# A change to a kernel

A Trainium2 kernel in raw Bass. Each change is traced through the code before it is run; then its result is given, and at the end why.

## The inputs

From the reference program:

~~~python
kernel_name = 'mk_conv_seq_d4_conv_nchw256_r2_3ae6a3'
~~~

The reference program's inputs, by name, type and shape:

~~~text
x: float32 [4, 128, 96, 96]
L0_conv_mag_w: float32 [128, 128]
L0_conv_mag_b: float32 [128]
L0_conv_phase_w: float32 [256, 256]
L0_conv_phase_b: float32 [256]
L0_conv_mag_gamma: float32 [128]
L0_conv_mag_beta: float32 [128]
L0_conv_mag_mean: float32 [128]
L0_conv_mag_var: float32 [128]
L0_conv_phase_gamma: float32 [256]
L0_conv_phase_beta: float32 [256]
L0_conv_phase_mean: float32 [256]
L0_conv_phase_var: float32 [256]
L0_conv_alpha: float32 [1]
L1_conv_cv1_w: float32 [64, 128]
L1_conv_cv1_b: float32 [64]
L1_conv_scale_w: float32 [1, 64, 1, 1]
L1_conv_in_proj_w: float32 [128, 64]
L1_conv_conv_w: float32 [64, 1, 3, 3]
L1_conv_conv_b: float32 [64]
L1_conv_x_proj_w: float32 [4, 10, 64]
L1_conv_dt_w: float32 [4, 64, 8]
L1_conv_dt_b: float32 [4, 64]
L1_conv_A_logs: float32 [256, 1]
L1_conv_Ds: float32 [256]
L1_conv_ln_g: float32 [64]
L1_conv_ln_b: float32 [64]
L1_conv_out_proj_w: float32 [64, 64]
L1_conv_cv2_w: float32 [128, 64]
L1_conv_cv2_b: float32 [128]
L2_conv_cpe1_w: float32 [128, 1, 3, 3]
L2_conv_cpe1_b: float32 [128]
L2_conv_n1_g: float32 [128]
L2_conv_n1_b: float32 [128]
L2_conv_inproj_w: float32 [128, 128]
L2_conv_inproj_b: float32 [128]
L2_conv_actproj_w: float32 [128, 128]
L2_conv_actproj_b: float32 [128]
L2_conv_dwc_w: float32 [128, 1, 3, 3]
L2_conv_dwc_b: float32 [128]
L2_conv_qk_w: float32 [128, 256]
L2_conv_qk_b: float32 [256]
L2_conv_lepe_w: float32 [128, 1, 3, 3]
L2_conv_lepe_b: float32 [128]
L2_conv_outproj_w: float32 [128, 128]
L2_conv_outproj_b: float32 [128]
L2_conv_cpe2_w: float32 [128, 1, 3, 3]
L2_conv_cpe2_b: float32 [128]
L2_conv_n2_g: float32 [128]
L2_conv_n2_b: float32 [128]
L2_conv_fc1_w: float32 [128, 512]
L2_conv_fc1_b: float32 [512]
L2_conv_fc2_w: float32 [512, 128]
L2_conv_fc2_b: float32 [128]
L3_conv_weight: float32 [128, 128, 3, 3]
~~~

## The kernel

This version passes the check below. Parts that the changes do not touch are left out, as marked.

~~~python
from contextlib import ExitStack
import numpy as np
import concourse.bass as bass
from concourse import mybir
F32 = mybir.dt.float32
BF16 = mybir.dt.bfloat16
ACT = mybir.ActivationFunctionType
ALU = mybir.AluOpType
ds = bass.ds
P = 128
CM = 64
ROWS = 8
HALF = ROWS // 2
# ... lines 14 to 20 stand in the diff
TAPS = [(0, 0), (0, -1), (0, 1), (-1, 0), (1, 0), (-1, -1), (-1, 1), (1, -1), (1, 1)]
VECTOR_TAPS = (1, 2, 3, 4, 5, 6)
CHAIN = 1 + len(VECTOR_TAPS)
HOST_COLS = ["mag_b", "mag_gamma", "mag_beta", "mag_mean", "mag_var", "ph_b", "ph_gamma", "ph_beta", "ph_mean", "ph_var",
             "alpha", "l1_dtb0", "l1_dtb1", "l1_A0", "l1_A1", "l1_gb", "l1_scale", "l1_cb", "l1_cv1b", "cv2_b",
             "cpe1_b", "n1_g", "n1_b", "in_b", "act_b", "dwc_b", "q_b", "lepe_b", "out_b", "cpe2_b", "n2_g", "n2_b",
             "fc2_b", "fc1_b", "taps", "l1taps", "l1_D"]
CHIP_COLS = ["fc1_o", "mag_s", "mag_o", "mag_ns", "mag_no", "ph_s", "ph_o", "ph_ns", "ph_no", "nalpha", "xz_b",
             "in_o", "act_o", "q_bs", "q_b1", "q_nb", "w3_s", "spare", "zero", "one", "part", "eps", "tiny", "Dsum", "root", "root2"]
def tap_column(tap):
    return 3 * (tap[0] + 1) + tap[1] + 1
def pipelined(eng, count, stages, unrolled=False):
    deepest = max(lag for lag, _ in stages)
    def step(t, parity, whole):
        for lag, stage in stages:
            if whole or 0 <= t - lag < count:
                stage(t - lag, (parity - lag) % 2)
    start = min(deepest + 1, count)
    pairs = 0 if unrolled else (count - 1 - start) // 2
    for t in range(start):
        step(t, t % 2, False)
    if pairs >= 2:
        with eng.Fori(0, pairs, 1) as k:
            for u in range(2):
                step(2 * k + (start + u), (start + u) % 2, True)
        start += 2 * pairs
    for t in range(start, count + deepest):
        step(t, t % 2, False)
# ... lines 49 to 66 left out
def overlapped(eng, count, runs, static=()):
    def blocks(t):
        return [[t - start - lag for lag, _ in stages] for start, stages in runs]
    def active(t):
        found = []
        for n, bs in enumerate(blocks(t)):
            if any(0 <= b < count for b in bs):
                if n in static or not all(1 <= b <= count - 2 for b in bs):
                    return None
                found.append(n)
        return found
    stop = max(start + max(lag for lag, _ in stages) for start, stages in runs) + count
    t = 0
    while t < stop:
        inside, pairs = active(t), 0
        while inside and t + 2 * pairs + 1 < stop and active(t + 2 * pairs) == inside == active(t + 2 * pairs + 1):
            pairs += 1
        if pairs >= 2:
            with eng.Fori(0, pairs, 1) as k:
                for u in range(2):
                    for n in inside:
                        start, stages = runs[n]
                        for lag, stage in stages:
                            stage(2 * k + (t + u - start - lag), (t + u - start - lag) % 2)
            t += 2 * pairs
            continue
        for bs, (start, stages) in zip(blocks(t), runs):
            for b, (lag, stage) in zip(bs, stages):
                if 0 <= b < count:
                    stage(b, b % 2)
        t += 1
def build(nc, t, out):
    B, _, S, _ = t["x"].shape
    NB = S // ROWS
# ... lines 101 to 109 left out
    scratch = {c: nc.dram_tensor("scratch_" + c, [P, SP * SP], F32).ap() for c in ("cpe1", "dwc", "lepe")}
    def done(i, b):
        return i * NB + (b + (1 + CREDIT))
# ... lines 113 to 117 left out
    with ctx:
# ... lines 119 to 123 left out
        def pair(bank):
            return psum[:, bank:bank + 2, 0:HC]
# ... lines 126 to 128 left out
        R = [sb(f"region{k}", [P, REGION]) for k in range(4)]
        def padded(k):
            return R[k][:, 0:SP * SP].rearrange("p (h w) -> p h w", w=SP)
        def flat(k, b):
            return R[k][:, ds(BLK * b, BLK)]
        def prow(k, b, dh=0, dw=0, rows=ROWS, skip=0):
            return padded(k)[:, ds(ROWS * b + (1 + dh + skip), rows), 1 + dw:1 + dw + S]
        work = sb("work", [P, 6 * BLK + 2 * REP])
        def tile(n):
            return work[:, n * BLK:(n + 1) * BLK]
        def region_tile(k, n):
            return R[k][:, n * BLK:(n + 1) * BLK]
        def halves(ap):
            return ap.rearrange("p (a c) -> p a c", a=2)
# ... lines 143 to 163 left out
        convs = ("cpe1", "dwc", "lepe", "cpe2")
        shifted = {c: mat(c + "_shifted", 3 * P) for c in convs[:3]}
        w_in, w_act, w_q, w_out = mat("w_in"), mat("w_act"), mat("w_q"), mat("w_out")
# ... lines 167 to 185 left out
        def col(name, n=0, rows=slice(0, P)):
            return cols[rows, at[name] + n:at[name] + n + 1]
        def tap_weight(conv, tap):
            return col("taps", 9 * convs.index(conv) + tap_column(tap))
        def chain_tap(eng, i, conv, n, k, tile_of):
            def stage(b, p):
                tgt = by_row(tile_of(p))
                eng.wait_ge(tap_done[n - 1], tapped(i, b))
                eng.scalar_tensor_tensor(out=tgt, in0=prow(k, b, *TAPS[n]), scalar=tap_weight(conv, TAPS[n]), in1=tgt,
                                         op0=ALU.mult, op1=ALU.add).then_inc(tap_done[n], 1)
# ... lines 196 to 236 left out
        e1 = {k: signal(f"e1_{k}", o) for k, o in (
            ("centre", "a"), ("conv", "p"), ("t", "v"), ("yc", "p"), ("sq", "a"), ("var", "p"), ("log", "a"), ("rstd", "a"), ("tn", "v"))}
        e2_centre = signal("e2_centre", "a")
        e2_in = signal("e2_in", "p")
        e2_mm = signal("e2_mm", "p")
        e2_ti = signal("e2_ti", "v")
        e2_act = signal("e2_act", "a")
        e2_conv = signal("e2_conv", "p")
        e2_sum = signal("e2_sum", "v")
        e2_v = signal("e2_v", "a")
# ... lines 247 to 375 left out
        def by_row(ap):
            return ap.rearrange("p (r w) -> p r w", w=S)
        def is_first(b):
            return isinstance(b, int) and b == 0
        def following(b):
            return b if isinstance(b, int) and b == NB - 1 else b + 1
# ... lines 382 to 412 left out
        def scanned(eng, i, sweep, key, b, back):
            if sweep == 1 and isinstance(b, int) and b < back:
# ... lines 415 to 421 left out
        def _(sp):
# ... lines 423 to 431 left out
            def load_x(i):
                def stage(b, p):
                    if isinstance(b, int) and b < 2:
                        if not isinstance(i, int):
# ... lines 436 to 447 left out
            def middle(i):
                def load_tok_table(b, p):
                    if is_first(b):
                        sp.wait_ge(e2_sum, done(i, (8 * BLK - 1) // SP // ROWS + 1))
# ... lines 452 to 456 left out
                def stored_rows(b):
                    return ds(ROWS * SP * b, (ROWS + 2 if isinstance(b, int) and b == NB - 1 else ROWS) * SP)
# ... lines 459 to 463 left out
                def rows_landed(stored, b, p):
                    if not (isinstance(b, int) and b == NB - 1):
                        sp.wait_ge(stored[1 - p], landed(i, b + 1, 1 - p))
                        sp.sem_inc(rows_seen, 1)
                def stored_before(stored, b, p):
                    if not (isinstance(b, int) and b < 2):
# ... lines 470 to 475 left out
                def load_x_shifted(b, p):
                    rows_landed(x_stored, b, p)
                    sp.wait_ge(e1["conv"], done(i, b - 2))
                    fetch_shifted("cpe1", b, p, x_shifted[p])
                def store_ti(b, p):
# ... lines 481 to 485 left out
                    sp.dma_start(scratch["dwc"][:, stored_rows(b)], R[3][:, stored_rows(b)]).then_inc(ti_stored[p], 16)
                def load_ti_shifted(b, p):
                    rows_landed(ti_stored, b, p)
                    if b < 2:
                        sp.wait_ge(e1["conv"], done(i, NB - 2 + b))
                        sp.sem_inc(rows_seen, 1)
                    sp.wait_ge(e2_conv, done(i, b - 2))
                    fetch_shifted("dwc", b, p, ti_shifted[p])
                def store_v(b, p):
                    sp.wait_ge(e2_v, done(i, b))
                    sp.dma_start(scratch["lepe"][:, stored_rows(b)], R[0][:, stored_rows(b)]).then_inc(v_stored, 16)
                def load_shifted(b, p):
                    if is_first(b):
                        sp.wait_ge(e2_conv, done(i, NB - 1))
# ... lines 500 to 534 left out
        def _(g):
            credit(g, "g")
            g.wait_ge(ready, 1)
            def middle(i):
# ... lines 539 to 549 left out
                def du(sweep, b, p):
# ... lines 551 to 553 left out
                    g.tensor_tensor(tile(2 + p), tile(p), flat(2, sweep_block(sweep, b)), ALU.mult).then_inc(c["du"], 1)
                def add_y(sweep, b, p):
# ... lines 556 to 558 left out
                    y = flat(3, sweep_block(sweep, b))
                    g.wait_ge(c["hc"], done(i, b))
                    g.tensor_tensor(y, y, tile(4 + p), ALU.add).then_inc(c["y"], 1)
                chained(g, NB, [(2, add_y), (0, du)])
                def gate(b, p):
                    g.wait_ge(d_norm, done(i, b))
                    g.tensor_tensor(flat(1, b)[0:CM], tile(2 + p)[CM:P], flat(1, b)[CM:P], ALU.mult).then_inc(d_gate, 1)
# ... lines 566 to 575 left out
                def ta(b, p):
                    g.wait_ge(f2_lepe, done(i, b))
                    g.tensor_tensor(tile(2 + p), tile(2 + p), flat(2, b), ALU.mult).then_inc(f2_ta, 1)
# ... lines 579 to 584 left out
        def _(a):
# ... lines 586 to 588 left out
            a.activation(col("root"), col("mag_var"), ACT.Sqrt, bias=col("eps"))
            a.activation(col("root2"), col("ph_var"), ACT.Sqrt, bias=col("eps"))
# ... lines 591 to 595 left out
            def relus(i):
                def stage(b, p):
# ... lines 598 to 600 left out
                    a.activation(low_pos[p], low, ACT.Relu, bias=col("mag_o"), scale=col("mag_s"))
                    a.activation(low_neg[p], low, ACT.Relu, bias=col("mag_no"), scale=col("mag_ns"))
                    a.activation(halves(hs_pos[p]), pair(0), ACT.Relu, bias=col("ph_o"), scale=col("ph_s"))
                    a.activation(halves(hs_neg[p]), pair(0), ACT.Relu, bias=col("ph_no"), scale=col("ph_ns"))\
                        .then_inc(l0_relu, 1)
                return stage
            def silu_z(i):
                def stage(b, p):
# ... lines 609 to 611 left out
                    for half, up in ((slice(0, CM), 0), (slice(CM, P), 1)):
                        a.activation(pad_rows(3, b, half, up=up), rows_of(pair(3))[0:CM], ACT.Identity,
                                     bias=col("xz_b", rows=slice(0, CM)))
                    a.activation(halves(flat(1, b)[CM:P]), pair(3)[CM:P], ACT.Silu, bias=col("xz_b", rows=slice(CM, P)))\
                        .then_inc(a_act, 1)
                return stage
            def scale_out(i, bank):
                def stage(b, p):
                    a.wait_ge(h_mm, done(i, b))
                    a.wait_ge(h_store[p], landed(i, b, p))
                    a.activation(halves(tile(p)), pair(bank(p)), ACT.Copy, scale=col("w3_s")).then_inc(h_scale, 1)
                return stage
            def conv_run(i):
                def silu_u(b, p):
                    a.wait_ge(b_mm, done(i, b))
                    a.activation(halves(flat(2, b)[0:CM]), pair(2 * p)[0:CM], ACT.Silu, bias=col("l1_cb", rows=slice(0, CM)))
                    turned = R[2][CM:P, 0:N].rearrange("p (w h) -> p h w", h=S)[:, ds(ROWS * b, ROWS), :]
                    a.activation(turned.rearrange("p (a r) w -> p a r w", a=2), rows_of(pair(2 * p))[CM:P], ACT.Silu,
                                 bias=col("l1_cb", rows=slice(CM, P))).then_inc(b_act, 1)
                return [(3, silu_u)]
            def middle(i, following_runs):
                def soft(sweep, b, p):
# ... lines 634 to 637 left out
                    a.activation(halves(tile(p)), pair(2 * p), ACT.Abs, bias=col(f"l1_dtb{sweep}")).then_inc(c["abs"], 1)
                    a.wait_ge(c["abs"], done(i, b))
                    a.activation(tile(p), tile(p), ACT.Exp, scale=-1.0).then_inc(c["exp"], 1)
                    a.activation(pair(2 * p), pair(2 * p), ACT.Relu, bias=col(f"l1_dtb{sweep}")).then_inc(c["relu"], 1)
                    a.wait_ge(c["exp"], done(i, b))
                    a.activation(tile(p), tile(p), ACT.Ln, bias=col("one")).then_inc(c["log"], 1)
                def decay(sweep, b, p):
                    c = c_sets[sweep]
                    a.wait_ge(c["step"], done(i, b))
                    if sweep == 0 or is_first(b) or (isinstance(b, int) and b == 1):
# ... lines 648 to 653 left out
                def turned(b, p):
                    a.wait_ge(d_yc, done(i, b - 2))
                    y = R[3][CM:P, 0:N].rearrange("p (w h) -> p h w", h=S)[:, ds(ROWS * b, ROWS), :]
                    a.activation(by_row(tile(4 + p))[CM:P], y, ACT.Copy).then_inc(d_turned, 1)
                def squares(b, p):
                    a.wait_ge(d_yc, done(i, b))
                    a.wait_ge(d_norm, done(i, b - 2))
                    a.activation(halves(tile(p)), pair(2 * p), ACT.Square).then_inc(d_sq, 1)
                def root(b, p):
                    a.wait_ge(d_var, done(i, b))
                    a.activation(halves(tile(p)), pair(4), ACT.Ln, bias=col("eps")).then_inc(d_log, 1)
                    a.wait_ge(d_log, done(i, b))
                    a.activation(tile(p), tile(p), ACT.Exp, scale=-0.5).then_inc(d_rstd, 1)
                a.preload_act_table_set("natural_log_exp_and_others")
                all_done(a, i, c_sets[1]["y"])
                norm_run = [(0, turned), (2, root), (1, squares)]
                def first_tap(b, p):
                    a.wait_ge(g_t, done(i, b - 2))
                    a.wait_ge(f2_t2, done(i, following(b)))
                    a.activation(by_row(chain_tile(p)), prow(1, b), ACT.Identity, scale=tap_weight("cpe2", TAPS[0]),
                                 bias=col("cpe2_b")).then_inc(tap_done[0], 1)
                def squares(b, p):
                    if is_first(b):
                        a.wait_ge(d_gate, done(i, NB - 1))
                    a.wait_ge(e1["yc"], done(i, b))
                    a.wait_ge(e1["tn"], done(i, b - 2))
                    a.activation(halves(tile(2 + p)), pair(2 + 2 * p), ACT.Square).then_inc(e1["sq"], 1)
                def root(b, p):
                    a.wait_ge(e1["var"], done(i, b))
                    a.activation(halves(tile(2 + p)), pair(6), ACT.Ln, bias=col("eps")).then_inc(e1["log"], 1)
                    a.wait_ge(e1["log"], done(i, b))
                    a.activation(tile(2 + p), tile(2 + p), ACT.Exp, scale=-0.5).then_inc(e1["rstd"], 1)
                def cpe1_centre(b, p):
                    if isinstance(b, int) and b < 2:
                        a.wait_ge(d_norm, done(i, NB - 2 + b))
                    a.wait_ge(d_out, done(i, b))
                    a.wait_ge(e1["t"], done(i, b - 2))
                    a.activation(by_row(tile(p)), prow(0, b), ACT.Identity, scale=tap_weight("cpe1", TAPS[0]),
                                 bias=col("cpe1_b")).then_inc(e1["centre"], 1)
# ... lines 693 to 699 stand in the diff
                def dwc_centre(b, p):
                    if is_first(b):
                        a.wait_ge(borders, i * 5 + 4)
                    a.wait_ge(e2_ti, done(i, b))
# ... lines 704 to 710 stand in the diff
                    a.activation(by_row(region_tile(3, p)), prow(0, b), ACT.Copy).then_inc(f1_stage, 1)
                def key_exp(b, p):
                    kin = token_psum(p)
                    if isinstance(b, int) and b < 2:
                        a.wait_ge(e2_v, done(i, NB - 2 + b))
                    a.wait_ge(f1_bias, done(i, b))
                    a.wait_ge(f1_kv, done(i, b - 2))
                    a.activation(tile(2 + p), tile(p), ACT.Relu, scale=-1.0).then_inc(f1_min, 1)
# ... lines 719 to 725 stand in the diff
                    a.wait_ge(f2_phi, done(i, b - 2))
                    for j in range(2):
                        last = a.activation(region_tile(3, 8 + p)[:, HC * j:HC * (j + 1)], psum[:, QUERY + j, 0:HC], ACT.Relu,
                                            scale=-1.0, bias=col("q_nb", j))
                    last.then_inc(f2_min, 1)
                    a.wait_ge(f2_min, done(i, b))
                    a.activation(region_tile(3, 8 + p), region_tile(3, 8 + p), ACT.Exp, scale=-1.0).then_inc(f2_exp, 1)
                def next_query_exp(b, p):
                    if not (isinstance(b, int) and b == NB - 1):
                        query_exp(b + 1, 1 - p)
                def reciprocal(b, p):
                    a.wait_ge(f2_den, done(i, b))
                    a.activation(pair(2), pair(2), ACT.Ln, bias=col("tiny")).then_inc(f2_log, 1)
                    a.wait_ge(f2_log, done(i, b))
                    a.activation(pair(2), pair(2), ACT.Exp, scale=-1.0).then_inc(f2_z, 1)
                query_exp(0, 0)
                all_done(a, i, f1_kv)
                a.preload_act_table_set("natural_log_exp_and_others")
                def lepe_centre(b, p):
                    a.wait_ge(f2_lepe, done(i, b - 2))
                    a.activation(by_row(tile(4 + p)), prow(0, b), ACT.Identity, scale=tap_weight("lepe", TAPS[0]),
                                 bias=col("lepe_b")).then_inc(f2_centre, 1)
                pipelined(a, NB, [(2, lepe_centre), (0, next_query_exp), (0, reciprocal)])
                def g_squares(b, p):
                    a.wait_ge(g_yc, done(i, b))
                    a.wait_ge(g_tn, done(i, b - 2))
                    a.activation(halves(tile(2 + p)), pair(2), ACT.Square).then_inc(g_sq, 1)
                def g_root(b, p):
                    a.preload_act_table_set("natural_log_exp_and_others")
                    a.wait_ge(g_var, done(i, b))
                    a.activation(halves(tile(2 + p)), pair(6), ACT.Ln, bias=col("eps")).then_inc(g_log, 1)
                    a.wait_ge(g_log, done(i, b))
                    a.activation(tile(2 + p), tile(2 + p), ACT.Exp, scale=-0.5).then_inc(g_rstd, 1)
                def gelu(j):
                    def stage(b, p):
                        a.wait_ge(g_fc1, steps(i, b, 4, 4 * CREDIT + j + 1))
                        a.activation(halves(tile(4 + j)), pair(0), ACT.Gelu, bias=col("fc1_o", j)).then_inc(g_gelu, 1)
                    return stage
                def sign(b, p):
                    a.wait_ge(g_x3, done(i, b))
                    a.activation(signs()[:, ds(ROWS * b + 1, ROWS), 1:1 + S],
                                 flat(3, b).rearrange("p (r w) -> p r w", w=S), ACT.Sign).then_inc(g_sign, 1)
# ... lines 768 to 770 left out
                overlapped(a, NB, [(0, mlp)] + following_runs)
            overlapped(a, NB, [(0, [(3, silu_z(0)), (0, relus(0))]), (NB, conv_run(0))])
# ... lines 773 to 778 left out
        def _(pe):
# ... lines 780 to 798 left out
            def product(bank, terms):
                for s in range(2):
                    for n, (weights, moving) in enumerate(terms):
                        last = pe.matmul(psum[:, bank + s, 0:HC], weights[:, :], moving(s),
                                         start=(n == 0), stop=(n == len(terms) - 1))
                return last
            def flat_rows(k, b):
                return lambda s: R[k][:, ds(BLK * b + HC * s, HC)]
            def image_rows(k, b, dh=0, dw=0):
                return lambda s: prow(k, b, dh, dw, rows=HALF, skip=HALF * s)
            def static(ap):
                return lambda s: ap[:, HC * s:HC * (s + 1)]
            def shifted_taps(conv, bank, p, fresh):
                rows = shifted_rows(p).rearrange("p (j r w) -> p j r w", j=4, w=SP)
                for dw in range(3):
                    for j in range(4):
                        for s in range(2):
                            c0, half = P * dw + 32 * j, slice(CM * s, CM * s + CM)
                            last = pe.matmul(psum[32 * j:32 * j + 32, bank + s, 0:HC], shifted[conv][half, c0:c0 + 32],
                                             rows[half, j, :, dw:dw + S], start=(fresh and dw == 0), stop=(dw == 2))
                return last
            def l0(i):
                def stage(b, p):
                    pe.wait_ge(l0_high, done(i, b))
                    pe.wait_ge(l0_relu, done(i, b - 1))
                    product(0, [(ph_a, lambda s: high[p][:, 1 + HALF * s:1 + HALF * (s + 1), :]),
# ... lines 825 to 828 left out
            def xz(i):
                def stage(b, p):
                    pe.wait_ge(l0_out, done(i, b))
                    pe.wait_ge(a_act, done(i, b - 1))
                    product(3, [(w_xz, image_rows(0, b))]).then_inc(a_mm, 1)
# ... lines 834 to 849 left out
            def conv_run(i):
                def l1_conv(b, p):
                    if isinstance(b, int) and b < 2:
# ... lines 853 to 866 left out
            def middle(i, following_runs):
                def dt(sweep, b, p):
                    scanned(pe, i, sweep, "step", b, 2)
                    product(2 * p, [(w_dt[sweep], flat_rows(2, sweep_block(sweep, b)))]).then_inc(c_sets[sweep]["dt"], 1)
                def bc(sweep, b, p):
                    c = c_sets[sweep]
                    scanned(pe, i, sweep, "h", b, 1)
                    whole = flat(2, sweep_block(sweep, b))
# ... lines 875 to 878 left out
                    product(6, [(w_C[sweep], flat_rows(2, sweep_block(sweep, b)))]).then_inc(c["C"], 1)
                all_done(pe, i, b_act)
                chained(pe, NB, [(3, bc), (0, dt)])
                def yc(b, p):
# ... lines 883 to 885 left out
                    product(2 * p, [(cen64, static(tile(4 + p)))]).then_inc(d_yc, 1)
                def var(b, p):
                    pe.wait_ge(d_sq, done(i, b))
                    pe.wait_ge(d_log, done(i, b - 1))
                    product(4, [(avg128, static(tile(p)))]).then_inc(d_var, 1)
                def l1_out(b, p):
                    pe.wait_ge(d_gate, done(i, b))
                    pe.wait_ge(d_out, done(i, b - 1))
                    product(6, [(w_l1out, flat_rows(1, b))]).then_inc(d_mm, 1)
                norm_run = [(4, l1_out), (2, var), (1, yc)]
                def convolve(b, p):
                    if is_first(b):
                        pe.wait_ge(d_norm, done(i, NB - 2))
                    pe.wait_ge(e1["t"], done(i, b - 1))
                    pe.wait_ge(x_shifted[p], i * (32 * NB) + (b * 32 + (64 - 32 * p)))
                    pe.sem_inc(shift_begun, 1)
                    shifted_taps("cpe1", 0, p, True).then_inc(e1["conv"], 1)
                def centre(b, p):
                    pe.wait_ge(e1["t"], done(i, b))
                    pe.wait_ge(e1["tn"], done(i, b - 2))
                    product(2 + 2 * p, [(cen128, image_rows(1, b))]).then_inc(e1["yc"], 1)
                def var(b, p):
                    if is_first(b):
                        pe.wait_ge(d_out, done(i, NB - 1))
                    pe.wait_ge(e1["sq"], done(i, b))
                    pe.wait_ge(e1["log"], done(i, b - 1))
                    if b > AHEAD:
                        pe.wait_ge(e2_ti, done(i, b - AHEAD - 1))
                    product(6, [(avg128, static(tile(2 + p)))]).then_inc(e1["var"], 1)
                cpe1_run = [(1, convolve), (3, var), (2, centre)]
                def input_rows(b, p):
                    pe.wait_ge(e1["tn"], done(i, b))
                    pe.wait_ge(e1["log"], done(i, min(b + AHEAD, NB - 1)))
                    pe.wait_ge(e2_ti, done(i, b - 1))
# ... lines 920 to 940 stand in the diff
                    pe.wait_ge(f1_vT, done(i, b - 2))
                    for n in range(NT):
                        tokens = region_tile(3, p)[:, P * n:P * (n + 1)]
                        pe.matmul(kin[:, n, 0:P], tokens, w_k[:, :], start=True, stop=True)
                        last = pe.transpose(kin[:, n, P:2 * P], tokens, ident[:, :])
                    last.then_inc(f1_mm, 1)
                def query(b, p):
                    pe.wait_ge(f2_phi, done(i, b - 1))
                    for j in range(2):
                        for s in range(2):
                            last = pe.matmul(psum[CM * s:CM * s + CM, QUERY + j, 0:HC], w_q[:, CM * j:CM * j + CM],
                                             image_rows(0, b)(s), start=True, stop=True)
                    last.then_inc(f2_q, 1)
                def kv_sum(b, p):
                    if isinstance(b, int) and b == NB - 1:
                        pe.wait_ge(f1_bias, done(i, NB - 2))
                        pe.wait_ge(f1_vT, done(i, NB - 2))
                        query(0, 0)
                    if is_first(b):
                        pe.wait_ge(e2_act, done(i, NB - 1))
                    pe.wait_ge(f1_vT, done(i, b))
                    pe.wait_ge(f1_kc, done(i, b))
                    pe.wait_ge(f1_ks, done(i, b))
                    pe.sem_inc(f1_sum_begun, 1)
                    turned = kcs(p).rearrange("p n (w c) -> p n w c", w=2)
                    for n in range(NT):
                        first = isinstance(b, int) and b == 0 and n == 0
                        final = isinstance(b, int) and b == NB - 1 and n == NT - 1
                        for j in range(4):
                            last = pe.matmul(psum[32 * j:32 * j + 32, 0, 0:2 * 32],
                                             tile(4 + p)[:, P * n + 32 * j:P * n + 32 * j + 32],
                                             turned[:, n, :, 32 * j:32 * j + 32], start=first, stop=final)
                    for n in range(NT):
                        j = n % 4
                        first = isinstance(b, int) and b == 0 and n < 4
                        final = isinstance(b, int) and b == NB - 1 and n + 4 >= NT
# ... lines 977 to 983 stand in the diff
                pe.wait_ge(kv_vec, i * 4 + 1)
                pe.matmul(psum[:, 5, 0:P], acc[:, 0:P], ident[:, :], start=True, stop=True)
                pe.matmul(psum[:, 5, P:2 * P], acc[:, P:2 * P], ident[:, :], start=True, stop=True)
                pe.matmul(psum[:, 4, 300:301], acc[:, 2 * P:3 * P], col("part"), start=True, stop=True)\
                    .then_inc(kv_pe, 1)
                pe.wait_ge(kv_vec, i * 4 + 2)
                pe.matmul(psum[:, 0, 0:P], ident[:, :], turned[:, 0:P], start=True, stop=False)
                pe.matmul(psum[:, 0, 0:P], rotT[:, :], turned[:, P:2 * P], start=False, stop=True).then_inc(kv_pe, 1)
                pe.wait_ge(kv_vec, i * 4 + 3)
                pe.matmul(psum[:, 1, 0:P], rot[:, :], kv[:, :], start=True, stop=True).then_inc(kv_pe, 1)
                pe.wait_ge(kv_vec, i * 4 + 4)
                def next_query(b, p):
                    if not (isinstance(b, int) and b == NB - 1):
                        query(b + 1, 1 - p)
                def denominator(b, p):
                    pe.wait_ge(f2_phi, done(i, b))
                    pe.wait_ge(f2_phiz, done(i, b - 1))
                    for j in range(2):
                        last = pe.matmul(psum[:, 2 + j, 0:HC], kmean[j][:, :], static(tile(p))(j), start=True, stop=True)
                    last.then_inc(f2_den, 1)
                def attend(b, p):
                    pe.wait_ge(f2_qc, done(i, b))
                    pe.wait_ge(f2_qs, done(i, b))
                    pe.wait_ge(f2_lepe, done(i, b - 1))
                    pe.sem_inc(shift_begun, 1)
                    for which, weights in enumerate((kv, kv_rot)):
                        for j in range(2):
                            for s in range(2):
# ... lines 1012 to 1016 left out
                def convolve(b, p):
                    pe.wait_ge(v_shifted[p], i * (32 * NB) + (b * 32 + (64 - 32 * p)))
                    pe.sem_inc(shift_begun, 1)
                    shifted_taps("lepe", 4, p, False).then_inc(f2_conv, 1)
                def project(b, p):
                    pe.wait_ge(f2_ta, done(i, b))
                    pe.wait_ge(f2_t2, done(i, b - 1))
                    product(0, [(w_out, static(tile(2 + p)))]).then_inc(f2_out, 1)
                pipelined(pe, NB, [(2, attend), (2, convolve), (3, project), (0, next_query), (0, denominator)], unrolled=True)
                def g_centre(b, p):
                    pe.wait_ge(g_t, done(i, b))
                    pe.wait_ge(g_tn, done(i, b - 1))
                    product(2, [(cen128, flat_rows(3, b))]).then_inc(g_yc, 1)
                def g_variance(b, p):
                    pe.wait_ge(g_sq, done(i, b))
                    pe.wait_ge(g_log, done(i, b - 1))
                    product(6, [(avg128, static(tile(2 + p)))]).then_inc(g_var, 1)
                def up(j):
                    def stage(b, p):
# ... lines 1036 to 1040 left out
                        product(0, [(fc1[:, P * j:P * (j + 1)], flat_rows(2, b))]).then_inc(g_fc1, 1)
# ... lines 1042 to 1055 left out
                overlapped(pe, NB, [(0, mlp)] + following_runs, static=(2,))
            overlapped(pe, NB, [(0, [(3, xz(0)), (0, l0(0))]), (NB, conv_run(0))], static=(1,))
# ... lines 1058 to 1062 left out
        def _(v):
# ... lines 1064 to 1084 left out
            for name, root_name in (("mag", "root"), ("ph", "root2")):
# ... lines 1086 to 1089 left out
                link(v.tensor_tensor(col(name + "_o"), col(name + "_o"), col(name + "_beta"), ALU.add))
# ... lines 1091 to 1096 left out
            for j in range(2):
                v.tensor_scalar(col("q_b1", j), col("q_bs", 2 * j), 1.0, None, ALU.add)
                v.tensor_scalar(col("q_nb", j), col("q_bs", 2 * j), -1.0, None, ALU.mult)
                v.memset(kmean[j][:, :], 0.0)
            for conv in ("cpe1", "cpe2"):
                v.tensor_scalar(tap_weight(conv, (0, 0)), tap_weight(conv, (0, 0)), 1.0, None, ALU.add)
            link(v.reduce_sum(col("Dsum"), cols[:, at["l1_D"]:at["l1_D"] + 4], mybir.AxisListType.X))
            link(v.tensor_tensor(shift_mask[:, :], ident[:, 0:32], ident[:, 32:64], ALU.add))
            link(v.tensor_tensor(shift_mask[:, :], shift_mask[:, :], ident[:, 64:96], ALU.add))
            link(v.tensor_tensor(shift_mask[:, :], shift_mask[:, :], ident[:, 96:128], ALU.add))
# ... lines 1107 to 1113 left out
            v.tensor_scalar(w_act[:, :], raw_act, col("n1_g"), None, ALU.mult)
# ... lines 1115 to 1127 left out
            v.tensor_tensor(col("in_o"), psum[:, 3, 2:3], col("in_b"), ALU.add)
            v.tensor_tensor(col("act_o"), psum[:, 3, 3:4], col("act_b"), ALU.add)
            v.tensor_tensor(cols[:, at["fc1_o"]:at["fc1_o"] + 4], psum[:, 3, 4:8], cols[:, at["fc1_b"]:at["fc1_b"] + 4], ALU.add)
            link(v.memset(R[0][:, :], 0.0))
            v.sem_inc(ready, 1)
            def begin(i, over):
                def split(b, p):
# ... lines 1135 to 1140 left out
                    v.tensor_tensor(pairs, xr[:, :, 0::2], xr[:, :, 1::2], ALU.add).then_inc(l0_steps, 1)
                    v.wait_ge(l0_steps, steps(i, b, 3, 1))
                    v.tensor_tensor(quads, pairs[:, 0::2, :], pairs[:, 1::2, :], ALU.add).then_inc(l0_steps, 1)
# ... lines 1144 to 1153 left out
                def join(b, p):
# ... lines 1155 to 1158 left out
                    v.scalar_tensor_tensor(out=low_pos[p], in0=low_neg[p], scalar=col("nalpha"), in1=low_pos[p],
                                           op0=ALU.mult, op1=ALU.add).then_inc(l0_join, 1)
                    v.scalar_tensor_tensor(out=hs_pos[p], in0=hs_neg[p], scalar=col("nalpha"), in1=hs_pos[p],
                                           op0=ALU.mult, op1=ALU.add).then_inc(l0_join, 1)
# ... lines 1163 to 1166 left out
                    v.tensor_tensor(prow(0, b).rearrange("p (r e) w -> p r e w", e=2),
                                    hs_pos[p].rearrange("p (r e w) -> p r e w", e=2, w=S),
                                    out_low.rearrange("p (r w) -> p r w", w=S).unsqueeze(2).broadcast_to((P, HALF, 2, S)),
                                    ALU.add).then_inc(l0_out, 1)
                return [(0, split), (2, join)]
            def conv_run(i):
                def first_tap(b, p):
# ... lines 1174 to 1177 left out
                    v.tensor_scalar(by_row(tile(p)), prow(3, b, -1, -1), col("l1taps", 0), None, ALU.mult)\
                        .then_inc(b_taps[0], 1)
                def second_tap(b, p):
                    v.wait_ge(b_taps[0], done(i, b))
                    v.scalar_tensor_tensor(out=by_row(tile(4 + p)), in0=prow(3, b, -1, 0), scalar=col("l1taps", 1),
                                           in1=by_row(tile(p)), op0=ALU.mult, op1=ALU.add).then_inc(b_taps[1], 1)
                def third_tap(b, p):
                    v.wait_ge(b_taps[1], done(i, b))
                    v.wait_ge(b_mm, done(i, b - 2))
                    v.scalar_tensor_tensor(out=by_row(tile(6 + p)), in0=prow(3, b, -1, 1), scalar=col("l1taps", 2),
                                           in1=by_row(tile(4 + p)), op0=ALU.mult, op1=ALU.add).then_inc(b_taps[2], 1)
                return [(2, first_tap), (2, second_tap), (2, third_tap)]
            def middle(i, following_runs):
                def step_size(sweep, b, p):
# ... lines 1192 to 1194 left out
                    v.tensor_tensor(halves(tile(p)), halves(tile(p)), pair(2 * p), ALU.add).then_inc(c["step"], 1)
# ... lines 1196 to 1200 left out
                def scan(sweep, b, p):
# ... lines 1202 to 1207 left out
                    v.tensor_tensor_scan(way(tile(6 + p)), way(tile(4 + p)), way(bu_flat), initial=start,
                                         op0=ALU.mult, op1=ALU.add).then_inc(c["h"], 1)
                def outputs(sweep, b, p):
# ... lines 1211 to 1213 left out
                    y = flat(3, b) if sweep == 0 else tile(4 + p)
                    v.tensor_tensor(halves(y), halves(tile(6 + p)), pair(6), ALU.mult).then_inc(c["hc"], 1)
                chained(v, NB, [(3, input_term), (3, scan), (3, outputs), (1, step_size)])
                def rows(b, p):
# ... lines 1218 to 1220 left out
                    v.scalar_tensor_tensor(out=tile(4 + p)[0:CM], in0=flat(2, b)[0:CM], scalar=col("Dsum", rows=slice(0, CM)),
                                           in1=flat(3, b)[0:CM], op0=ALU.mult, op1=ALU.add).then_inc(d_rows, 1)
                def normalise(b, p):
                    v.wait_ge(d_rstd, done(i, b))
                    v.wait_ge(d_gate, done(i, b - 2))
                    v.tensor_tensor(halves(tile(2 + p)), halves(tile(p)), pair(2 * p), ALU.mult).then_inc(d_norm, 1)
                def residual(b, p):
                    v.wait_ge(d_mm, done(i, b))
                    for s in range(2):
                        x = prow(0, b, rows=HALF, skip=HALF * s)
                        last = v.scalar_tensor_tensor(out=x, in0=pair(6)[:, s].rearrange("p (r w) -> p r w", w=S),
                                                      scalar=col("cv2_b"), in1=x, op0=ALU.add, op1=ALU.add)
                    last.then_inc(d_out, 1)
                norm_run = [(5, residual), (3, normalise), (0, rows)]
                def add_taps(b, p):
                    v.wait_ge(side_taps, sided(i, "cpe1", b, 2))
                    v.wait_ge(e1["conv"], done(i, b))
                    v.tensor_tensor(prow(1, b).rearrange("p (a r) w -> p a r w", a=2), by_rows(tile(p)),
                                    rows_of(pair(0)), ALU.add).then_inc(e1["t"], 1)
                def normalise(b, p):
                    v.wait_ge(e1["rstd"], done(i, b))
                    v.tensor_tensor(halves(flat(2, b)), halves(tile(2 + p)), pair(2 + 2 * p), ALU.mult)\
                        .then_inc(e1["tn"], 1)
                def side_tap(conv, k, acc, n, centre):
                    def stage(b, p):
                        if n == 1:
                            v.wait_ge(centre, done(i, b))
                        else:
                            v.wait_ge(side_taps, sided(i, conv, b, 1))
                        v.scalar_tensor_tensor(out=by_row(tile(acc + p)), in0=prow(k, b, *TAPS[n]),
                                               scalar=tap_weight(conv, TAPS[n]), in1=by_row(tile(acc + p)),
                                               op0=ALU.mult, op1=ALU.add).then_inc(side_taps, 1)
                    return stage
                left = side_tap("cpe1", 0, 0, 1, e1["centre"])
                right = side_tap("cpe1", 0, 0, 2, e1["centre"])
                cpe1_run = [(1, left), (1, right), (4, normalise), (1, add_taps)]
                def ti(b, p):
                    v.wait_ge(e2_in, done(i, b))
                    v.tensor_scalar(prow(3, b).rearrange("p (a r) w -> p a r w", a=2), rows_of(pair(6)), col("in_o"),
                                    None, ALU.add).then_inc(e2_ti, 1)
                def add_taps(b, p):
# ... lines 1262 to 1272 stand in the diff
                    v.wait_ge(f1_ks, done(i, b - 2))
                    v.tensor_tensor(by_tile(tile(p)), token_psum(p)[:, :, 0:P],
                                    kbias[:, :].unsqueeze(1).broadcast_to((P, NT, P)), ALU.add).then_inc(f1_bias, 1)
                def key_phi(b, p):
                    v.wait_ge(f1_exp, done(i, b))
                    v.scalar_tensor_tensor(out=tile(2 + p), in0=tile(p), scalar=1.0, in1=tile(2 + p), op0=ALU.add,
                                           op1=ALU.max).then_inc(f1_k, 1)
                def key_turned(b, p):
                    v.wait_ge(f1_k, done(i, b))
                    v.wait_ge(f1_tab[p], landed(i, b, p))
                    v.wait_ge(f1_kv, done(i, b - 2))
# ... lines 1284 to 1290 stand in the diff
                    v.wait_ge(f2_qs, done(i, b - 2))
                    for j in range(2):
                        half = slice(HC * j, HC * (j + 1))
                        last = v.scalar_tensor_tensor(out=tile(p)[:, half], in0=psum[:, QUERY + j, 0:HC], scalar=col("q_b1", j),
                                                      in1=region_tile(3, 8 + p)[:, half], op0=ALU.add, op1=ALU.max)
                    last.then_inc(f2_phi, 1)
                def next_query_phi(b, p):
                    if not (isinstance(b, int) and b == NB - 1):
                        query_phi(b + 1, 1 - p)
                all_done(v, i, f1_kv)
                heads = headmask[:, :].rearrange("p (j c) -> p j c", j=4)
                for which in range(2):
                    compact = psum[:, 0, 32 * which:32 * which + 32].unsqueeze(1).broadcast_to((P, 4, 32))
                    v.tensor_tensor(region_tile(3, 4)[:, P * which:P * (which + 1)].rearrange("p (j c) -> p j c", j=4),
                                           compact, heads, ALU.mult)
                v.tensor_copy(region_tile(3, 4)[:, 2 * P:3 * P], psum[:, 1, 0:P]).then_inc(kv_vec, 1)
                query_phi(0, 0)
                v.wait_ge(kv_pe, i * 3 + 1)
                v.tensor_copy(region_tile(3, 5)[:, 0:2 * P], psum[:, 5, 0:2 * P])
                for j in range(2):
                    own = slice(CM * j, CM * j + CM)
                    for s in range(2):
                        half = slice(CM * s, CM * s + CM)
                        last = v.tensor_scalar(kmean[j][half, half], headmask[own, own], psum[own, 4, 300:301], 1.0 / N,
                                               ALU.mult, ALU.mult)
                last.then_inc(kv_vec, 1)
                v.wait_ge(kv_pe, i * 3 + 2)
                for j in range(2):
                    own = slice(CM * j, CM * j + CM)
# ... lines 1320 to 1325 left out
                def bank_tap(n):
                    def stage(b, p):
# ... lines 1328 to 1331 left out
                        v.scalar_tensor_tensor(out=rows_of(pair(4)),
                                               in0=prow(0, b, *TAPS[n]).rearrange("p (a r) w -> p a r w", a=2),
                                               scalar=tap_weight("lepe", TAPS[n]), in1=rows_of(pair(4)),
                                               op0=ALU.mult, op1=ALU.add).then_inc(side_taps, 1)
                    return stage
                def add_taps(b, p):
# ... lines 1338 to 1340 left out
                    v.tensor_tensor(halves(tile(2 + p)), halves(tile(4 + p)), pair(4), ALU.add).then_inc(f2_lepe, 1)
                def weigh(b, p):
                    v.wait_ge(f2_z, done(i, b))
                    v.tensor_tensor(halves(tile(p)), halves(tile(p)), pair(2), ALU.mult).then_inc(f2_phiz, 1)
                def residual2(b, p):
                    v.wait_ge(f2_out, done(i, b))
                    for s in range(2):
                        x = prow(1, b, rows=HALF, skip=HALF * s)
                        last = v.scalar_tensor_tensor(out=x, in0=pair(0)[:, s].rearrange("p (r w) -> p r w", w=S),
                                                      scalar=col("out_b"), in1=x, op0=ALU.add, op1=ALU.add)
                    last.then_inc(f2_t2, 1)
                pipelined(v, NB, [(0, next_query_phi), (0, weigh), (1, bank_tap(1)), (1, bank_tap(2)), (1, add_taps),
                                  (2, residual2)])
                def tap_7(b, p):
                    acc = by_row(chain_tile(p))
                    v.wait_ge(tap_done[-1], tapped(i, b))
                    v.scalar_tensor_tensor(out=acc, in0=prow(1, b, *TAPS[7]), scalar=tap_weight("cpe2", TAPS[7]), in1=acc,
                                           op0=ALU.mult, op1=ALU.add).then_inc(g_tap7, 1)
                def tap_8(b, p):
                    v.wait_ge(g_tap7, done(i, b))
                    v.scalar_tensor_tensor(out=by_row(flat(3, b)), in0=prow(1, b, *TAPS[8]),
                                           scalar=tap_weight("cpe2", TAPS[8]), in1=by_row(chain_tile(p)),
                                           op0=ALU.mult, op1=ALU.add).then_inc(g_t, 1)
                def g_normalise(b, p):
                    v.wait_ge(g_rstd, done(i, b))
                    v.tensor_tensor(halves(flat(2, b)), halves(tile(2 + p)), pair(2), ALU.mult).then_inc(g_tn, 1)
                def x3(b, p):
                    v.wait_ge(g_fc2, done(i, b))
                    v.scalar_tensor_tensor(out=halves(flat(3, b)), in0=pair(4), scalar=col("fc2_b"),
                                           in1=halves(flat(3, b)), op0=ALU.add, op1=ALU.add).then_inc(g_x3, 1)
                taps = [(1, chain_tap(v, i, "cpe2", tap, 1, chain_tile)) for tap in VECTOR_TAPS]
                mlp = [(4, x3)] + taps + [(2, g_normalise), (1, tap_7), (1, tap_8)]
                overlapped(v, NB, [(0, mlp)] + following_runs)
            overlapped(v, NB, [(0, begin(0, False)), (NB, conv_run(0))])
# ... lines 1375 to 1402 left out
def layout(x):
# ... lines 1404 to 1422 left out
    columns = {
# ... lines 1424 to 1433 left out
        "taps": np.concatenate([l2[c + "_w"].reshape(P, 9) for c in ("cpe1", "dwc", "lepe", "cpe2")], axis=1),
# ... lines 1435 to 1451 left out
~~~

## The check

Each version is built for the chip and then run in the instruction-level simulator with its race detector on. The run must end, and the outputs must be finite and agree with the reference within bounds. A version can fail by a data race, a semaphore race, a deadlock, NaN or inf, wrong values, a read of memory that it has not written, or a refusal by the build. The simulator fills memory that was never written with NaN and refuses most reads of bytes that still belong to an earlier tile.

## Change 1, to the kernel above

~~~diff
--- before.py
+++ after.py
@@ -14,7 +14,7 @@
 BANK = 512
 CREDIT = 3
 QUERY = 6
-AHEAD = 6
+AHEAD = 5
 HEADS = 8
 RANK = 8
 EPS = 1e-5
@@ -693,7 +693,7 @@
                 cpe1_run = [(0, cpe1_centre), (3, root), (2, squares)]
                 def silu_act(b, p):
                     a.wait_ge(e2_mm, done(i, b))
-                    a.activation(halves(flat(2, b)), pair(0), ACT.Silu, bias=col("act_o")).then_inc(e2_act, 1)
+                    a.activation(halves(flat(2, b)), pair(4), ACT.Silu, bias=col("act_o")).then_inc(e2_act, 1)
                 def silu_v(b, p):
                     a.wait_ge(e2_sum, done(i, b))
                     a.activation(prow(0, b), by_row(tile(2 + p)), ACT.Silu).then_inc(e2_v, 1)
@@ -704,7 +704,7 @@
                     a.wait_ge(e2_sum, done(i, b - 2))
                     a.activation(by_row(tile(p)), prow(3, b), ACT.Identity, scale=tap_weight("dwc", TAPS[0]),
                                  bias=col("dwc_b")).then_inc(e2_centre, 1)
-                dwc_run = [(6, silu_act), (5, dwc_centre), (7, silu_v)]
+                dwc_run = [(4, dwc_centre), (6, silu_v), (7, silu_act)]
                 def stage(b, p):
                     a.wait_ge(e2_v, done(i, b))
                     a.wait_ge(f1_mm, done(i, b - 2))
@@ -719,7 +719,7 @@
                     a.wait_ge(f1_min, done(i, b))
                     a.activation(tile(2 + p), tile(2 + p), ACT.Exp, scale=-1.0).then_inc(f1_exp, 1)
                     a.activation(by_tile(tile(4 + p)), kin[:, :, P:2 * P], ACT.Copy).then_inc(f1_vT, 1)
-                overlapped(a, NB, [(0, norm_run), (NB + 1, cpe1_run), (2 * NB - 2, dwc_run),
+                overlapped(a, NB, [(0, norm_run), (NB + 1, cpe1_run), (2 * NB - 3, dwc_run),
                                    (3 * NB + 2, [(0, stage), (2, key_exp)])])
                 def query_exp(b, p):
                     a.wait_ge(f2_q, done(i, b))
@@ -920,21 +920,24 @@
                     product(6, [(w_in, flat_rows(2, b))]).then_inc(e2_in, 1)
                 def act(b, p):
                     if b == 0:
+                        pe.wait_ge(e1["tn"], done(i, NB - 1))
+                    pe.wait_ge(e2_act, done(i, b - 1))
+                    product(4, [(w_act, flat_rows(2, b))]).then_inc(e2_mm, 1)
+                def dwc(b, p):
+                    if b == 0:
                         pe.wait_ge(e1["t"], done(i, NB - 1))
-                    pe.wait_ge(e2_act, done(i, b - 1))
-                    product(0, [(w_act, flat_rows(2, b))]).then_inc(e2_mm, 1)
-                def dwc(b, p):
-                    if b < 2:
-                        pe.wait_ge(e1["tn"], done(i, NB - 1 - b))
+                    elif b == 1:
+                        pe.wait_ge(e1["tn"], done(i, NB - 2))
                     pe.wait_ge(ti_shifted[p], i * (32 * NB) + (b * 32 + (64 - 32 * p)))
                     pe.wait_ge(e2_sum, done(i, b - 2))
                     pe.sem_inc(shift_begun, 1)
-                    shifted_taps("dwc", 4 - 2 * p, p, True).then_inc(e2_conv, 1)
-                dwc_run = [(0, input_rows), (6, act), (6, dwc)]
+                    shifted_taps("dwc", 2 * p, p, True).then_inc(e2_conv, 1)
+                dwc_run = [(0, input_rows), (5, dwc), (7, act)]
                 def keys(b, p):
                     kin = token_psum(p)
                     if isinstance(b, int) and b < 2:
                         pe.wait_ge(e2_ti, done(i, NB - 1))
+                        pe.wait_ge(e2_act, done(i, NB - 1))
                         pe.wait_ge(e2_sum, done(i, NB - 2 + b))
                     pe.wait_ge(f1_stage, done(i, b))
                     pe.wait_ge(f1_bias, done(i, b - 2))
@@ -977,7 +980,7 @@
                         last = pe.matmul(psum[32 * j:32 * j + 32, 1, 0:P], ones32[:, :],
                                          tile(2 + p)[:, P * n:P * (n + 1)], start=first, stop=final)
                     last.then_inc(f1_kv, 1)
-                overlapped(pe, NB, [(0, norm_run), (NB + 1, cpe1_run), (2 * NB - 2, dwc_run),
+                overlapped(pe, NB, [(0, norm_run), (NB + 1, cpe1_run), (2 * NB - 3, dwc_run),
                                     (3 * NB + 2, [(4, kv_sum), (1, keys)])], static=(1, 2))
                 acc = region_tile(3, 4)
                 turned = region_tile(3, 5)
@@ -1262,11 +1265,11 @@
                     v.wait_ge(side_taps, sided(i, "dwc", b, 2))
                     v.wait_ge(e2_conv, done(i, b))
                     v.wait_ge(e2_v, done(i, b - 2))
-                    v.tensor_tensor(halves(tile(2 + p)), halves(tile(p)), pair(4 - 2 * p), ALU.add)\
+                    v.tensor_tensor(halves(tile(2 + p)), halves(tile(p)), pair(2 * p), ALU.add)\
                         .then_inc(e2_sum, 1)
                 left = side_tap("dwc", 3, 0, 1, e2_centre)
                 right = side_tap("dwc", 3, 0, 2, e2_centre)
-                dwc_run = [(6, left), (6, right), (0, ti), (6, add_taps)]
+                dwc_run = [(5, left), (5, right), (0, ti), (5, add_taps)]
                 def key_in(b, p):
                     v.wait_ge(f1_mm, done(i, b))
                     v.wait_ge(f1_kc, done(i, b - 2))
@@ -1284,7 +1287,7 @@
                     for which, given in enumerate((f1_kc, f1_ks)):
                         v.tensor_tensor(by_pairs(kcs(p)[:, :, P * which:P * (which + 1)]), by_pairs(by_tile(tile(2 + p))),
                                         tok_table(p, which), ALU.mult).then_inc(given, 1)
-                overlapped(v, NB, [(0, norm_run), (NB + 1, cpe1_run), (2 * NB - 2, dwc_run),
+                overlapped(v, NB, [(0, norm_run), (NB + 1, cpe1_run), (2 * NB - 3, dwc_run),
                                    (3 * NB + 2, [(3, key_phi), (2, key_in), (3, key_turned)])])
                 def query_phi(b, p):
                     v.wait_ge(f2_exp, done(i, b))
~~~

### Trace

1. Hunks in order.
 - `AHEAD` 6 to 5: the lead of `var` over `input_rows` in banks 6 and 7.
 - `silu_act` reads `pair(4)` instead of `pair(0)`.
 - ACT `dwc_run`: lags become centre 4, `silu_v` 6, `silu_act` 7, reordered.
 - ACT start of the dwc run: 2NB-2 to 2NB-3.
 - PE: `act` writes bank 4 and waits `e1["tn"]`; `dwc` writes bank `2 * p` with new first waits; lags 0, 5, 7; `keys` gains an `e2_act` wait.
 - PE start 2NB-3.
 - Vector `add_taps` reads `pair(2 * p)` and still writes `tile(2 + p)`; its taps and sum go to lag 5.
 - Vector start 2NB-3.

2. Which NB? `input_rows(b)` waits `e1["log"]` of block b+AHEAD, whose `var` must already be issued on PE. In the passing code `var(c)` is at slot NB+4+c and `input_rows(b)` at 2NB-2+b, so the newest `var` is block b+NB-6. AHEAD = 6 gives NB = 12, used below for numbers. In the new code `var(c)` is at 16+c and `input_rows(b)` at 21+b, so the newest is b+5, which equals AHEAD = 5.

3. Banks 6 and 7. `input_rows(0)` at slot 21 follows `var(5)` (slot 21, cpe1 run first) and waits log(5). `var(6)` at 22 has b > 5 and waits `e2_ti` of block 0. A middle trip: `input_rows(4)` at 25 waits log(9), with `var(9)` at 25 ahead of it. From `input_rows(7)` on, min gives 11 and `var(11)` was at 27. The vector ti(b) is at 21+b, so ti(0) precedes what `var(6)` needs. No cycle and no overlap in these banks.

4. Bank 4 and 5 for `act`. Block 11 of cpe1 (p = 1) is the last user, through `centre`, `squares` and `normalise`. `pe.wait_ge(e1["tn"], done(i, NB - 1))` closes it; vector `normalise(11)` is at 13+4+11 = 28 and `act(0)` at 28, and nothing of `normalise(11)` depends on `act`. Later trips wait `e2_act` of b-1.

5. Banks 0 to 3 for `dwc`. dwc(0) at 26 writes 0 and 1 after t(11), the last read of `pair(0)`. dwc(1) at 27 writes 2 and 3 after tn(10), block 10 being their last cpe1 user. From b = 2 the `e2_sum` wait covers the reader. The PE run is static, so `elif b == 1` sees integers. `keys` waits ti(11), act(11) and sum(10) or sum(11); `token_psum` is left out, but stage(0) on ACT is also issued after `silu_v(11)` (both slot 38, dwc run first), which waits sum(11). Banks 0 and 1 for `kv_sum(0)` at 42 come after `keys(1)` at 40 with sum(11).

6. SBUF `tile(p)`. dwc_centre(0) on ACT is now at 21+4 = 25 and writes `tile(0)`, read last by cpe1 `add_taps(10)` at vector slot 24. Does anything order them? ACT issues `squares(10)` earlier in slot 25; it waits `e1["yc"]` of 10, and that PE product waits `e1["t"]` of 10. Block 1 is covered by `squares(11)` at 26 in the same way. The `borders` producer is left out.

7. SBUF `tile(2 + p)`. cpe1 uses it for squares, then Ln and Exp in `root`, then `normalise` reads it: `v.tensor_tensor(halves(flat(2, b)), halves(tile(2 + p)), pair(2 + 2 * p), ALU.mult)`. dwc `add_taps` writes `halves(tile(2 + p))`. For block 10 (p = 0), `squares(10)` is at ACT slot 25, `root(10)` at 26, `normalise(10)` at vector slot 27. dwc `add_taps(0)`, also `tile(2)`, is at vector slot 21+5 = 26. Formerly it was 22+6 = 28, behind `normalise(10)`. In general: 2NB+2 against 2NB+3, so NB does not matter.

8. Do its waits hold it back from `root(10)`? `add_taps(0)` waits `side_taps`, `e2_conv` of 0 and `e2_v` of -2 (credit).
 - The side taps wait `e2_centre(0)`, issued on ACT in slot 25, before `root(10)` in 26. This orders it after `squares(10)`, not after `root(10)`.
 - `e2_conv(0)`: PE in slot 26 issues `var(10)`, then `input_rows(5)`, which waits log(10), then dwc(0). So the Ln of block 10 is finished.
 - The following `a.activation(tile(2 + p), tile(2 + p), ACT.Exp, scale=-0.5).then_inc(e1["rstd"], 1)` raises `rstd(10)`. The only wait on `rstd(10)` is in `normalise(10)`, which sits after `add_taps(0)` on the vector queue. Earlier vector work in slot 26 waits only `rstd(9)`.
 So Exp(10) on ACT reads and writes `tile(2)` while the vector engine's write of the same bytes is ordered by nothing.

9. A consequence on any timing: `normalise(10)` follows `add_taps(0)` on one queue, so `tile(2)` holds either the dwc sum in place of the inverse root, or the Exp result over the sum that `silu_v(0)` needs, or a mix. The Trainium skill's architecture page says the engines run in parallel and that unsynchronised access to the same memory is a hazard. Blocks 11 and 1 repeat it in `tile(3)`: `add_taps(1)` at 27, `normalise(11)` at 28. There dwc(1) waits only tn(10) and `input_rows(6)` waits log(11), again not `rstd(11)`.

10. Could a deadlock come first? `add_taps(0)` needs dwc(0), which needs t(11) from vector slot 25 and the shifted rows in `ti_shifted`. Those loads wait `e1["conv"]` of 10 and 11 and stored ti rows; the printed waits form no cycle, and the SP schedule is left out. ACT `dwc_centre(0)` needs ti(0) from vector slot 21. `silu_act(0)` at 28 needs `act(0)` at 28, which needs tn(11) at 28 and hence `rstd(11)` from ACT slot 27. No cycle appears.

11. Weighing: the bank moves and the new AHEAD hold, but the sum moved up two vector slots past the last two normalisations and shares their tile. The unordered Exp and `add_taps` accesses exist on every schedule, so the race detector should report them; wrong values would follow behind. The forecast is a data race in SBUF on `tile(2)`.

Verdict before the run: it fails with a data race (chance of passing: 4 in 100).

### Result

The version failed with a data race.

~~~text
RaceCondition: Single-core race (core 0)
WRITE(work) without proper synchronization with prior op WRITE(work) which is Activation instruction #328, but this WRITE is only synchronized with Activation instructions through #327.
Prior Instruction I-2632 : ACT Activation wait:S[e1_log]>=R[Activation_tmp_2269] out=[dt.float32@work_set+1536:[[7744, 128], [1, 768]]] in=[dt.float32@work_set+1536:[[7744, 128], [1, 768]], 0, -0.5, 0] func=ActivationFunctionType.Exp  update:S[e1_rstd]++1
Current Instruction I-13004 : DVE TensorTensor wait:S[e2_v]>=R[DVE_tmp_12642] out=[dt.float32@work_set+1536:[[7744, 128], [1, 768]]] in=[dt.float32@work_set:[[7744, 128], [1, 768]], dt.float32@psum_set:[[4096, 128], [512, 2], [1, 384]]] op=AluOpType.add  update:S[e2_sum]++1
~~~

## Trying a fix

Steps 7 and 8 found it: I-2632 is the `Exp` of `root(10)`, I-13004 is dwc `add_taps(0)`, both writing `work` at 1536, `tile(2)`; ACT is covered only through #327. Lag 6 puts the sums behind `normalise(10)` and `normalise(11)`; a bare wait would leave those reads overwritten.

~~~diff
--- before.py
+++ after.py
@@ -1270,5 +1270,5 @@
                 left = side_tap("dwc", 3, 0, 1, e2_centre)
                 right = side_tap("dwc", 3, 0, 2, e2_centre)
-                dwc_run = [(5, left), (5, right), (0, ti), (5, add_taps)]
+                dwc_run = [(6, left), (6, right), (0, ti), (6, add_taps)]
                 def key_in(b, p):
                     v.wait_ge(f1_mm, done(i, b))
~~~

`normalise(10)` and `add_taps(0)` now share vector slot 27, and the cpe1 run is emitted first; block 1 follows `normalise(11)` in slot 28 likewise. `silu_v(0)`, in ACT slot 27 after `root(11)`, and `dwc(2)`, in PE slot 28, can still get the sum of block 0, so no cycle appears. The left-out SP order and `borders` producer remain the risk: the earlier `dwc` could meet a deadlock there that the race hid. Chance of passing: 84 in 100.

The patched version passed the check.

The run confirms that the lag of 6 leaves no race and that no deadlock stands behind it, the left-out SP order included; the patched version was not run on a chip. It cures the fault: the vector queue puts both sums behind the normalisations that read their tiles. It gives up the lag of 5 for the vector taps and sum, though not the earlier start. No run tested whether `left` and `right` had to move with `add_taps`.

## Why change 1 failed

The deciding rule is the one in the Trainium skill's architecture page: engines run in parallel and need a semaphore between them. Before the change, dwc `add_taps(0)` stood in vector slot 22 + 6 = 28, behind `normalise(10)` in slot 27. That stage waits `e1["rstd"]`, so queue order carried the wait over to the sum. A chip is harmed (not run): `normalise(10)` follows the overwriting sum on the same queue.

The trace in hindsight. The forecast before the first run was right, and by the real cause. Steps 7 and 8 decided it, and they hold: slot 26 against 27, with an order after the Ln of block 10 but not after its Exp. Step 2 inferred NB = 12 from the slots; the printed width of 768 with `ROWS` = 8 gives S = 96 and agrees. The failing run could not settle step 10, since the race was met first; the patched version ran to its end, so its order of stages has no deadlock. The second pair in step 9, `tile(3)` with blocks 1 and 11, is ordered there too, since `add_taps(1)` follows `normalise(11)` in slot 28. Step 5 left `token_psum` unseen and step 6 the `borders` producer; the pass reports no fault at either.

To carry over. When a stage of one pipelined run is moved to an earlier slot, list every tile and PSUM bank it shares with the tail of the run before it, and check that its waits, or the waits or a drain ahead of it in its queue, reach the last write and the last read of each, not just an earlier instruction of the same stage.
